# A change to a kernel

A Trainium2 kernel in raw Bass. Each change is traced through the code before it is run; then its result is given, and at the end why.

## The inputs

From the reference program:

~~~python
kernel_name = 'mk_seq_preln_d2_jaxref_r4_c357a1'
~~~

The reference program's inputs, by name, type and shape:

~~~text
L0_attn_x: float32 [4, 1024, 256]
L0_attn_Wp: float32 [256, 256]
L0_attn_bp: float32 [256]
L0_attn_Wq: float32 [256, 256]
L0_attn_bq: float32 [256]
L0_attn_Wk: float32 [256, 256]
L0_attn_bk: float32 [256]
L0_attn_Wv: float32 [256, 256]
L0_attn_bv: float32 [256]
L0_attn_Wo: float32 [256, 256]
L0_attn_bo: float32 [256]
L0_ffn_router_w: float32 [256, 8]
L0_ffn_router_b: float32 [8]
L0_ffn_expert_up: float32 [8, 1024, 256]
L0_ffn_expert_down: float32 [8, 256, 1024]
L1_attn_Wq: float32 [1024, 256]
L1_attn_Wk: float32 [1024, 256]
L1_attn_Wv: float32 [1024, 256]
L1_attn_Wa: float32 [1024, 256]
L1_attn_ba: float32 [1024]
L1_attn_Wb: float32 [16, 256]
L1_attn_bb: float32 [16]
L1_attn_Wg: float32 [16, 256]
L1_attn_bg: float32 [16]
L1_attn_WaR: float32 [1024, 256]
L1_attn_baR: float32 [1024]
L1_attn_Wo: float32 [256, 1024]
L1_attn_ln_w: float32 [256]
L1_attn_ln_b: float32 [256]
L1_ffn_w_gate: float32 [704, 256]
L1_ffn_w_up: float32 [704, 256]
L1_ffn_w_down: float32 [256, 704]
~~~

## The kernel

This version passes the check below. Parts that the changes do not touch are left out, as marked.

~~~python
from contextlib import ExitStack
import numpy as np
import concourse.bass as bass
from concourse import mybir
ALU = mybir.AluOpType
ACT = mybir.ActivationFunctionType
F32 = mybir.dt.float32
BF16 = mybir.dt.bfloat16
U32 = mybir.dt.uint32
AX = mybir.AxisListType.X
P = 128
D = 256
KD = D // P
LN_EPS = 1e-5
class Chain:
    def __init__(self, eng, sem, per_trip=0):
        self.eng, self.sem, self.base, self.per_trip, self.n, self.trip = eng, sem, 0, per_trip, 0, None
    def enter(self, trip, per_trip):
        self.base += self.n
        self.n, self.trip, self.per_trip = 0, trip, per_trip
    def leave(self, trips):
        assert self.n == self.per_trip, (self.n, self.per_trip)
        self.base += trips * self.per_trip
        self.n, self.trip = 0, None
    def link(self, ins, apart=False):
        self.n += 1
        ins.then_inc(self.sem, 1)
        at = self.base + self.n
        at = at if self.trip is None else self.trip * self.per_trip + at
        if apart and self.trip is not None:
            wait_apart(self.eng, self.sem, at)
        else:
            self.eng.wait_ge(self.sem, at)
# ... lines 34 to 36 left out
class Scope:
    def __init__(self, nc, stack, tag):
        self.nc, self.stack, self.tag = nc, stack, tag
    def sb(self, name, shape, dt=F32):
        return self.stack.enter_context(self.nc.sbuf_tensor(f"{self.tag}_{name}", shape, dt))
    def psum(self, name, cols=512):
        return self.stack.enter_context(self.nc.psum_tensor(f"{self.tag}_{name}", [P, cols], F32))
    def sem(self, name):
        return self.stack.enter_context(self.nc.semaphore(f"{self.tag}_{name}"))
def rows(ap2, n):
    return ap2.partition_broadcast(P)
def local_attention(nc, x_in, consts, w, x_out, B, S, H):
    DH = D // H
    NT = S // P
    SW = S + 2
    TRIPS = NT * B // 2
    UN = 4
    TRIPS2 = NT * B // UN
    scale = DH ** -0.5
    with ExitStack() as stack:
        m = Scope(nc, stack, "la")
        ident = m.sb("ident", [P, P])
        mhalf = m.sb("mhalf", [P, 1])
# ... lines 60 to 64 left out
        st = m.sb("st", [P, 2, 6]); mv = m.sb("mv", [P, 2, 2]); ve = m.sb("ve", [P, 2, 1]); rstd = m.sb("rstd", [P, 2, 1])
# ... lines 66 to 73 left out
        loaded = m.sem("loaded"); x_loaded = [m.sem(f"x_loaded{i}") for i in range(2)]
        var_ready = m.sem("var_ready"); rstd_ready = m.sem("rstd_ready"); z_ready = m.sem("z_ready")
        zT_psum = m.sem("zT_psum"); zT_ready = m.sem("zT_ready"); xp_psum = m.sem("xp_psum"); xp_ready = m.sem("xp_ready")
# ... lines 77 to 85 left out
        def _(sp):
# ... lines 87 to 109 left out
        def _(pool):
# ... lines 111 to 116 left out
        def _(dve):
# ... lines 118 to 155 left out
            def result(i, u):
                dve.wait_ge(proj_psum, i * UN + (u + 1))
                dve.wait_ge(stored[u], i * 16)
                nc.vector.tensor_tensor(y[:, u, :], ps_o[u % 2][:, 0:D], xb[:, u, :], ALU.add).then_inc(y_ready, 1)
# ... lines 160 to 165 left out
        def _(act):
            act.wait_ge(loaded, 16 * LOADS)
            with act.Fori(0, B) as b:
                with act.Fori(0, NT // 2) as i:
                    for u in range(2):
                        n = b * NT + i * 2 + u
                        act.wait_ge(zT_psum, n + 1)
                        nc.scalar.copy(zT[:, u], ps_t[u][:, 0:D].rearrange("p (k t) -> p k t", k=KD)).then_inc(zT_ready, 1)
# ... lines 174 to 177 left out
            act.wait_ge(xp_ready, KD * NT * B)
            by_batch = xpT[:].rearrange("p k (b s) -> p k b s", b=B)
            nc.scalar.copy(by_batch[:, :, :, 0:1], by_batch[:, :, :, S:S + 1]).then_inc(halo_ready, 1)
            nc.scalar.copy(by_batch[:, :, :, S + 1:S + 2], by_batch[:, :, :, 1:2]).then_inc(halo_ready, 1)
            act.wait_ge(halo_ready, 2)
            def copy_qkv(t, u):
                act.wait_ge(kv_used, t * UN)
                for j in range(4):
                    act.wait_ge(qkv_psum, t * (4 * UN) + (4 * u + j + 1))
                    dst, src = (qraw[:, u, :], ps_q[:, 0:D]) if j == 0 else (kv[:, u, j - 1, :], ps_kv[j - 1][:])
                    nc.scalar.copy(dst, src).then_inc(kv_copied, 1)
# ... lines 189 to 191 left out
            def copy_oT(t, u):
                act.wait_ge(oT_psum, t * UN + (u + 1))
                nc.scalar.copy(oT[:, u], ps_t[u % 2][:, 0:D].rearrange("p (k t) -> p k t", k=KD)).then_inc(oT_ready, 1)
            with act.Fori(0, B) as b:
                with act.Fori(0, NT // UN) as i:
                    t = b * (NT // UN) + i
                    act.wait_ge(qkv_psum, t * (4 * UN))
                    for u in range(UN):
                        nc.scalar.copy(win[:, u], xpT[:, :, bass.ds(b * SW + i * (UN * P) + u * P, P + 2)]).then_inc(win_ready, 1)
# ... lines 201 to 204 left out
        def _(pe):
            pe.wait_ge(loaded, 16 * LOADS)
            with pe.Fori(0, TRIPS) as t:
                for u in range(2):
                    n = t * 2 + u
                    pe.wait_ge(z_ready, n + 1)
                    for k in range(KD):
                        ins = nc.tensor.transpose(ps_t[u][:, k * P:(k + 1) * P], z[:, u, k * P:(k + 1) * P], ident[:])
                    ins.then_inc(zT_psum, 1)
                    pe.wait_ge(zT_ready, n + 1)
# ... lines 215 to 220 left out
            pe.wait_ge(xp_ready, KD * NT * B)
# ... lines 222 to 229 left out
            def output(t, u):
# ... lines 231 to 235 left out
                pe.wait_ge(y_ready, t * UN + max(u - 1, 0))
# ... lines 237 to 242 left out
def mixture_of_experts(nc, x_in, consts, w, x_out, T, E, F):
    TT = 512
    ST = TT // P
    TRIPS = T // TT
    FB = F // P
    UPS = 3
    with ExitStack() as stack:
        m = Scope(nc, stack, "moe")
        ident = m.sb("ident", [P, P]); mhalf = m.sb("mhalf", [P, 1]); iota = m.sb("iota", [P, E])
# ... lines 252 to 254 left out
        st = m.sb("st", [P, ST, 6]); mv = m.sb("mv", [P, ST, 2]); ve = m.sb("ve", [P, ST]); rstd = m.sb("rstd", [P, ST])
# ... lines 256 to 262 left out
        loaded = m.sem("loaded"); w_loaded = [m.sem(f"w_loaded{e}") for e in range(E)]
        x_loaded = [m.sem(f"x_loaded{b}") for b in range(2)]; var_ready = m.sem("var_ready"); rstd_ready = m.sem("rstd_ready"); z_ready = m.sem("z_ready")
        zT_psum = m.sem("zT_psum"); zT_ready = m.sem("zT_ready"); logit_psum = m.sem("logit_psum"); shifted = m.sem("shifted")
        exp_ready = m.sem("exp_ready"); chain = m.sem("chain"); up_psum = m.sem("up_psum"); h_ready = m.sem("h_ready")
        down_psum = m.sem("down_psum"); added = m.sem("added"); stored = [m.sem(f"stored{b}") for b in range(2)]
# ... lines 268 to 277 left out
        def _(sp):
            for dst, src in ((ident[:], consts["ident"]), (mhalf[:], consts["mhalf"]), (iota[:], consts["iota8"].partition_broadcast(P)),
                             (rw[:], w["router_w"].rearrange("(k p) n -> p k n", p=P)), (rb[:], w["router_b"].partition_broadcast(P))):
                sp.dma_start(dst, src).then_inc(loaded, 16)
            def load_x(i, b):
                sp.dma_start(acc[:, b], x_in[bass.ds(i * TT, TT), :].rearrange("(s p) d -> p s d", p=P)).then_inc(x_loaded[b], 16)
            load_x(0, 0)
            for e in range(E):
                sp.dma_start(up[:, e], w["upT"][e].rearrange("(k p) f -> p k f", p=P)).then_inc(w_loaded[e], 16)
                sp.dma_start(down[:, e], w["downT"][e].rearrange("(k p) f -> p k f", p=P)).then_inc(w_loaded[e], 16)
            def tile(i, b, trip, last):
                if not last:
                    sp.wait_ge(stored[1 - b], (trip + b) * 16)
                    load_x(i + 1, 1 - b)
                sp.wait_ge(added, (i + 1) * (E * ST))
                sp.dma_start(x_out[bass.ds(i * TT, TT), :].rearrange("(s p) d -> p s d", p=P), acc[:, b]).then_inc(stored[b], 16)
            every_tile(sp, tile)
            for b in range(2):
                sp.wait_ge(stored[b], 16 * (TRIPS // 2))
        @block.gpsimd
        def _(pool):
            pool.wait_ge(loaded, 16 * LOADS)
            with pool.Fori(0, TRIPS) as i:
                pool.wait_ge(var_ready, i + 1)
                nc.gpsimd.tensor_tensor(rstd[:], ve[:], mhalf[:].to_broadcast([P, ST]), ALU.pow).then_inc(rstd_ready, 1)
        @block.vector
        def _(dve):
            c = Chain(dve, chain)
            dve.wait_ge(loaded, 16 * LOADS)
            def norm(i, b, trip):
                dve.wait_ge(x_loaded[b], trip * 16 + 16)
                for s in range(ST):
                    ins = nc.vector.bn_stats(st[:, s, :], acc[:, b, s, :])
                c.link(ins, apart=True)
                for s in range(ST):
                    ins = nc.vector.bn_aggr(mv[:, s, :], st[:, s, :])
                c.link(ins)
                nc.vector.tensor_scalar(ve[:], mv[:, :, 1], LN_EPS, None, ALU.add).then_inc(var_ready, 1)
                dve.wait_ge(rstd_ready, i + 1)
                for s in range(ST):
                    nc.vector.tensor_scalar(z[:, s, :], acc[:, b, s, :], mv[:, s, 0:1], rstd[:, s:s + 1], ALU.subtract, ALU.mult).then_inc(z_ready, 1)
            def shift(i):
# ... lines 320 to 323 left out
                nc.vector.tensor_tensor(lm[:], lg[:], sm[:].unsqueeze(2).to_broadcast([P, ST, E]), ALU.subtract).then_inc(shifted, 1)
# ... lines 325 to 338 left out
            def tile(i, b, trip, last):
                for e in range(E):
# ... lines 341 to 347 left out
                    for s in range(ST):
# ... lines 349 to 351 left out
                        nc.vector.scalar_tensor_tensor(acc[:, b, s, :], ps_dn[s][:, 0:D], comb[:, b, s, e:e + 1], acc[:, b, s, :],
                                                       ALU.mult, ALU.add).then_inc(added, 1)
# ... lines 354 to 364 left out
        def _(act):
            def copy_zT(i, b):
                for k in range(KD):
                    act.wait_ge(zT_psum, i * KD + (k + 1))
                    nc.scalar.copy(zT[:, b, k, :], ps_t[:]).then_inc(zT_ready, 1)
# ... lines 370 to 372 left out
            def tile(i, b, trip, last):
                for e in range(E):
# ... lines 375 to 380 left out
                    for f in range(FB):
                        act.wait_ge(up_psum, i * (E * FB) + (e * FB + f + 1))
                        nc.scalar.activation(hT[e % 2][:, f, :], ps_up[(e * FB + f) % UPS][:], ACT.Gelu).then_inc(h_ready, 1)
# ... lines 384 to 387 left out
        def _(pe):
            pe.wait_ge(loaded, 16 * LOADS)
            def up_products(i, b, e):
                pe.wait_ge(w_loaded[e], 32)
                for f in range(FB):
                    n = e * FB + f
                    pe.wait_ge(h_ready, i * (E * FB) + max(n - UPS + 1, 0))
# ... lines 395 to 398 left out
            def down_products(i, e):
                pe.wait_ge(h_ready, i * (E * FB) + (e + 1) * FB)
# ... lines 401 to 406 left out
            def transposes(i):
                pe.wait_ge(shifted, i)
                for k in range(KD):
                    if k > 0:
                        pe.wait_ge(zT_ready, i * KD + k)
                    for s in range(ST):
                        pe.wait_ge(z_ready, i * ST + (s + 1))
                        ins = nc.tensor.transpose(ps_t[:, s * P:(s + 1) * P], z[:, s, k * P:(k + 1) * P], ident[:])
                    ins.then_inc(zT_psum, 1)
            def logits(i, b):
                pe.wait_ge(zT_ready, (i + 1) * KD)
# ... lines 418 to 435 left out
C = 32
HG = 4
def delta_consts():
# ... lines 439 to 445 left out
    nb = P // C
# ... lines 447 to 456 left out
def delta_attention(nc, x_in, consts, w, x_out, B, S, H, DH):
    DI = H * DH
# ... lines 459 to 462 left out
    with ExitStack() as stack:
        m = Scope(nc, stack, "da")
        ident = m.sb("ident", [P, P]); mhalf = m.sb("mhalf", [P, 1])
# ... lines 466 to 469 left out
        st = m.sb("st", [P, 2, 6]); mv = m.sb("mv", [P, 2, 2]); ve = m.sb("ve", [P, 2]); rstd = m.sb("rstd", [P, 2])
        e = m.sb("e", [P, 2, DI])
        sp = m.sb("sp", [P, 2, DI])
# ... lines 473 to 489 left out
        (loaded, x_loaded, var_ready, rstd_ready, z_ready, xn_ready, xT_psum, xT_ready, proj_psum, a_ready, k_ready, sq_ready, ss_ready, kinv_ready,
# ... lines 491 to 493 left out
         out_psum, out_ready, stored, xz_ready) = [m.sem(n) for n in names]
# ... lines 495 to 519 left out
        def _(sp_):
            rows_ = lambda a: a.partition_broadcast(P)
# ... lines 522 to 527 left out
            for dst, src in loads:
                sp_.dma_start(dst, src).then_inc(loaded, 16)
            def load_x(i):
                for b in range(B):
                    sp_.dma_start(x[b * C:(b + 1) * C, :], chunk_rows(x_in, i, b)).then_inc(x_loaded, 16)
            def chunk(i, last):
# ... lines 534 to 537 left out
                for b in range(B):
                    sp_.dma_start(chunk_rows(x_out, i, b), y[b * C:(b + 1) * C, :]).then_inc(stored, 16)
            load_x(0)
            every_chunk(sp_, chunk)
            sp_.wait_ge(stored, 16 * B * NCH)
        @block.gpsimd
        def _(pool):
            pool.wait_ge(loaded, 16 * LOADS)
            def norms(i):
                for n in range(2):
                    pool.wait_ge(var_ready, i * 2 + (n + 1))
                    nc.gpsimd.tensor_tensor(rstd[:, n:n + 1], ve[:, n:n + 1], mhalf[:], ALU.pow).then_inc(rstd_ready, 1)
            def chunk(i, last):
                pool.wait_ge(z_ready, i + 1)
                pool.wait_ge(out_ready, i)
                nc.gpsimd.tensor_tensor(xz[:], x[:], z[:], ALU.add).then_inc(xz_ready, 1)
                pool.wait_ge(ss_ready, i + 1)
                nc.gpsimd.tensor_tensor(kinv[:], ssm[:], mhalf[:].to_broadcast([P, H]), ALU.pow).then_inc(kinv_ready, 1)
# ... lines 556 to 558 left out
                nc.gpsimd.tensor_tensor(per_head(bv), per_head(v[:]), over_head(sig[:, 0:H]), ALU.mult).then_inc(bv_ready, 1)
                pool.wait_ge(q_ready, i + 1)
                for rec in range(2):
                    pool.wait_ge(g_ready, i * 4 + 2 * rec + 1)
                    pool.wait_ge(qp_ready, i * 2 + rec)
                    nc.gpsimd.tensor_tensor(Qp[rec][:], q[:], eG[:, rec], ALU.mult).then_inc(qp_ready, 1)
                nc.gpsimd.tensor_tensor(decay[:], fac[:, :, :, 0, :], prev_end[:], ALU.mult).then_inc(decay_ready, 1)
                pool.wait_ge(decay_ready, i + 1)
                pool.wait_ge(r_updated, i * NG)
                for rec in range(2):
                    st_ = M[:, rec].rearrange("p a b c -> p (a b) c")
                    nc.gpsimd.tensor_tensor(st_, st_, decay[:, rec].rearrange("p a b -> p (a b)").unsqueeze(2).to_broadcast([P, NHP * B, DH]), ALU.mult).then_inc(state_scaled, 1)
# ... lines 571 to 578 left out
        def _(dve):
# ... lines 580 to 583 left out
            dve.wait_ge(loaded, 16 * LOADS)
            flat = lambda a: a.rearrange("p q j c -> p (q j c)")
            def gram_mask(i, g, rec):
# ... lines 587 to 594 left out
                nc.vector.tensor_tensor(db[:, rec, 0, :, :, 1, :], nn[:, rec], eye[:].unsqueeze(1).unsqueeze(1).to_broadcast([P, 2, HJ, C]), ALU.add).then_inc(gram_ready, 1)
            def powers(i, g, lvl, rec):
                dve.wait_ge(dbl_psum, dbl_at(i, g, lvl, rec))
                out = power_ps[rec]
                if lvl > 0:
                    last = lvl == LEVELS - 1
                    ins = nc.vector.tensor_tensor(nn[:, rec] if last else db[:, rec, lvl % 2, :, :, 1, :], db[:, rec, (lvl - 1) % 2, :, :, 1, :], out[:, :, :, 1, :], ALU.add)
                    if last:
                        c.link(ins)
                        nc.vector.transpose(TT[:, rec, g % 2], nn[:, rec]).then_inc(y_ready, 1)
                        return
                nc.vector.tensor_copy(db[:, rec, lvl % 2, :, :, 0, :], out[:, :, :, 0, :])
                nc.vector.transpose(dbT[:, rec], out[:, :, :, 0, :]).then_inc(y_ready, 1)
            def add_bv(i, g):
                dve.wait_ge(w_psum, once(i, g))
                nc.vector.tensor_tensor(W[:, 0], wu_ps[:, :, 0], by_head(bv[:, g * GW:(g + 1) * GW]), ALU.add).then_inc(w_ready, 1)
            def clipped(i, g):
# ... lines 612 to 616 left out
                nc.vector.tensor_tensor(W[:, 1], wu_ps[:, :, 1], r[:], ALU.add).then_inc(wr_ready, 1)
            def update(i, g, rec):
                dve.wait_ge((ds_psum, dr_psum)[rec], once(i, g))
                st_ = M[:, rec, 2 * g:2 * g + 2].rearrange("p a b c -> p (a b c)")
                nc.vector.tensor_tensor(st_, pair[0][:, rec * 512:(rec + 1) * 512], st_, ALU.add).then_inc((s_updated, r_updated)[rec], 1)
            def layer_norms(i, step):
                def variance(n, src):
                    c.link(nc.vector.bn_stats(st[:, n], src[:]), apart=True)
                    c.link(nc.vector.bn_aggr(mv[:, n], st[:, n]))
                    nc.vector.tensor_scalar(ve[:, n:n + 1], mv[:, n, 1:2], LN_EPS, None, ALU.add).then_inc(var_ready, 1)
                if step == 0:
                    dve.wait_ge(x_loaded, i * (16 * B) + 16 * B)
                    variance(0, x)
                elif step == 1:
                    dve.wait_ge(rstd_ready, i * 2 + 1)
                    dve.wait_ge(xz_ready, i)
                    nc.vector.tensor_scalar(z[:], x[:], mv[:, 0, 0:1], rstd[:, 0:1], ALU.subtract, ALU.mult).then_inc(z_ready, 1)
                    dve.wait_ge(z_ready, i + 1)
                    variance(1, z)
                else:
                    dve.wait_ge(rstd_ready, i * 2 + 2)
# ... lines 638 to 640 left out
                    nc.vector.tensor_tensor(xn[:], xn[:], lnb[:], ALU.add).then_inc(xn_ready, 1)
            def chunk(i, last):
                for rec in range(2):
                    dve.wait_ge(proj_psum, i * 9 + (rec + 1))
                    nc.vector.tensor_tensor(sp[:, rec], pair[rec][:], ba[:, rec], ALU.add).then_inc(a_ready, 1)
# ... lines 646 to 649 left out
                nc.vector.tensor_tensor(bg[:], pair[3][:, 256:256 + 2 * H], bbg[:], ALU.add).then_inc(bg_ready, 1)
# ... lines 651 to 654 left out
                nc.vector.tensor_scalar(nsig[:], sig[:], -1.0, None, ALU.mult).then_inc(sig_ready, 1)
# ... lines 656 to 663 left out
                for rec in range(2):
                    dve.wait_ge(g_ready, i * 4 + 2 * rec + 1)
                    c.link(nc.vector.tensor_tensor(tmp[:], eG[:, rec], k[:], ALU.mult))
                    nc.vector.tensor_tensor(per_head(Kb[:, rec]), per_head(tmp[:]), over_head(nsig[:, rec * H:(rec + 1) * H]), ALU.mult).then_inc(kb_ready, 1)
# ... lines 668 to 670 left out
                    nc.vector.tensor_tensor(Km[:, rec], eGn[:, rec], k[:], ALU.mult).then_inc(km_ready, 1)
# ... lines 672 to 693 left out
                dve.wait_ge(stored, i * (16 * B))
                nc.vector.tensor_tensor(y[:], pair[1][:, 0:D], xz[:], ALU.add).then_inc(out_ready, 1)
            for step in range(3):
                layer_norms(0, step)
            with dve.Fori(0, NCH - 1) as i:
                c.enter(i, 40)
                chunk(i, False)
                c.leave(NCH - 1)
            chunk(NCH - 1, True)
        @block.scalar
        def _(act):
            def copy_u(i, g, rec):
                act.wait_ge((u_psum, ur_psum)[rec], once(i, g))
                for b in range(B):
                    ins = nc.scalar.copy(U[b * C:(b + 1) * C, rec, :, :, b, :], wu_ps[b * C:(b + 1) * C, :, 2 + rec])
                ins.then_inc((u_ready, ur_ready)[rec], 1)
            def copy_xT(i):
                act.wait_ge(xT_psum, i + 1)
                nc.scalar.copy(xnT[:], pair[3][:, 0:D].rearrange("p (k t) -> p k t", k=KD)).then_inc(xT_ready, 1)
            def chunk(i, last):
                act.wait_ge(proj_psum, i * 9 + 3)
                nc.scalar.copy(k[:], pair[2][:]).then_inc(k_ready, 1)
# ... lines 716 to 718 left out
                for rec in range(2):
                    act.wait_ge(a_ready, i * 2 + (rec + 1))
                    nc.scalar.activation(e[:, rec], sp[:, rec], ACT.Exp, scale=-1.0).then_inc(e_ready, 1)
                for rec in range(2):
                    act.wait_ge(e_ready, i * 2 + (rec + 1))
                    nc.scalar.activation(sp[:, rec], e[:, rec], ACT.Ln, bias=1.0).then_inc(sp_ready, 1)
# ... lines 725 to 731 left out
                for n, dst in ((0, FS[:, :, 1, :]), (1, FS[:, :, 0, :]), (2, FK[:, 0]), (3, FS[:, :, 2, :]), (4, FR[:, :, 0, :]), (5, FK[:, 1]), (6, FR[:, :, 1, :])):
                    act.wait_ge(ft_psum, i * 7 + (n + 1))
                    nc.scalar.copy(dst, pair[n % 4][:].rearrange("p (h t) -> p h t", t=P)).then_inc(ft_act, 1)
                for s in range(NG):
# ... lines 736 to 738 left out
                    nc.scalar.copy(by_head(o[:, s * GW:(s + 1) * GW]), po_ps[:, :, 1]).then_inc(o_ready, 1)
                act.wait_ge(oT_psum, i + 1)
                nc.scalar.copy(oT, pair[0][:].rearrange("p (h t) -> p h t", t=P)).then_inc(oT_ready, 1)
                if not last:
                    copy_xT(i + 1)
            act.wait_ge(loaded, 16 * LOADS)
# ... lines 745 to 747 left out
        def _(pe):
            mm = nc.tensor.matmul
            apart = lambda sem, at: wait_apart(pe, sem, at)
# ... lines 751 to 760 left out
            def double(i, g, lvl, rec):
                if lvl == 0:
                    apart(gram_ready, gram_at(i, g, rec))
                    apart(y_ready, i * (10 * NG) + 10 * g)
                else:
                    apart(y_ready, y_at(i, g, lvl - 1, rec))
# ... lines 767 to 775 left out
            def state_w(i, g, rec):
                if rec == 0:
                    apart(ur_ready, i * NG + g)
                else:
                    apart(u_ready, once(i, g))
# ... lines 781 to 786 left out
            def state_parts(i, g, rec):
                apart(o_ready, i * NG + g)
# ... lines 789 to 795 left out
            def solve(i, g, rec):
                apart((w_ready, wr_ready)[rec], once(i, g))
                apart(y_ready, y_at(i, g, LEVELS - 1, rec))
# ... lines 799 to 802 left out
            def inner_parts(i, g, rec):
                apart((u_ready, ur_ready)[rec], once(i, g))
# ... lines 805 to 811 left out
            def state_update(i, g, rec):
                for q_ in range(2):
                    for j in range(HJ):
                        col = (g * HG + 2 * j + q_) * DH
                        ins = mm(pair[0][feat(q_), rec * 512 + j * B * DH:rec * 512 + (j + 1) * B * DH], Km[:, rec, col:col + DH],
# ... lines 817 to 823 left out
            def transpose_x(i):
                pe.wait_ge(xn_ready, i + 1)
                for kk in range(KD):
                    ins = nc.tensor.transpose(pair[3][:, kk * P:(kk + 1) * P], xn[:, kk * P:(kk + 1) * P], ident[:])
                ins.then_inc(xT_psum, 1)
            def chunk(i, last):
# ... lines 830 to 843 left out
                for rec in range(2):
                    pe.wait_ge(sp_ready, i * 2 + (rec + 1))
                    for half in range(2):
                        ins = mm(pair[2 + rec][:, half * 512:(half + 1) * 512], cum[:], sp[:, rec, half * 512:(half + 1) * 512], start=True, stop=True)
                    ins.then_inc(proj_psum, 1)
                pe.wait_ge(q_ready, i + 1)
                for rec in range(2):
                    for hp in range(NHP):
                        ins = mm(pair[0][:, rec * 512 + hp * 2 * B:rec * 512 + (hp + 1) * 2 * B], sp[:, rec, hp * P:(hp + 1) * P], ends[:], start=True, stop=True)
                ins.then_inc(proj_psum, 1)
                for n, (src, ready) in enumerate((
# ... lines 855 to 858 left out
                    for sem, at in ready:
                        pe.wait_ge(sem, at)
                    for hp in range(NHP):
                        ins = nc.tensor.transpose(pair[n % 4][:, hp * P:(hp + 1) * P], src[:, hp * P:(hp + 1) * P], ident[:])
                    ins.then_inc(ft_psum, 1)
                pe.wait_ge(ft_act, i * 7 + 7)
                for slot in range(NG + 1):
                    g, s = slot, slot - 1
                    if slot == 1:
                        apart(state_scaled, i * 2 + 2)
                    for what in ORDER:
                        if what[0] in "GD":
                            if g >= NG:
                                continue
                            if what[0] == "D":
                                double(i, g, what[1], what[2])
                                continue
                            apart(*((r_updated, i * NG + max(s, 0)) if what[1] == 0 else (mask_done, gram_at(i, g, 0))))
                            gram(i, g, what[1])
                        elif s >= 0:
                            rec = int(what[1])
                            if what[0] == "S" and rec == 0:
                                apart(mask_done, gram_at(i, min(g, NG - 1), 1))
                            {"W": state_w, "V": state_parts, "U": solve, "I": inner_parts, "S": state_update}[what[0]](i, s, rec)
                pe.wait_ge(r_updated, (i + 1) * NG)
                pe.wait_ge(o_ready, (i + 1) * NG)
                for hp in range(NHP):
                    ins = nc.tensor.transpose(pair[0][:, hp * P:(hp + 1) * P], o[:, hp * P:(hp + 1) * P], ident[:])
                ins.then_inc(oT_psum, 1)
                if not last:
                    transpose_x(i + 1)
                pe.wait_ge(oT_ready, i + 1)
                for hp in range(NHP):
                    ins = mm(pair[1][:, 0:D], oT[:, hp, :], wo[:, hp, :], start=(hp == 0), stop=(hp == NHP - 1))
                ins.then_inc(out_psum, 1)
            pe.wait_ge(loaded, 16 * LOADS)
            transpose_x(0)
# ... lines 896 to 927 stand in the diff
                n = min(P, I - r * P)
                items.append((w[name][r * P:r * P + n, :], n, D, [guT[j][:, k, r * P:r * P + n] for k in range(KD)]))
# ... lines 930 to 935 stand in the diff
            for dst, src in ((ident[:], consts["ident"]), (mhalf[:], consts["mhalf"])):
# ... lines 937 to 1066 stand in the diff
            for n, (_, rows_, cols, dst) in enumerate(items):
                pe.wait_ge(w_quantised, n + 1)
                pe.wait_ge(wT_ready, n)
                for k in range(len(dst)):
                    width = min(P, cols - k * P)
                    ins = nc.tensor.transpose(ps_h[k // 4][0:width, (k % 4) * P:(k % 4) * P + rows_],
# ... lines 1073 to 1111 stand in the diff
    T = B * S
    streams = [nc.dram_tensor(f"stream{i}", (T, D), F32).ap() for i in range(3)]
    consts = {n: a[n] for n in ("ident", "mhalf", "iota8", "cum", "ends", "mask", "eye")}
    local_attention(nc, a["x"], consts, {n: a["L0_" + n] for n in ("WpT", "WqT", "WkvT", "WoT", "bp", "bq", "bk", "bv", "bo")}, streams[0], B, S, 16)
    mixture_of_experts(nc, streams[0], consts, {n: a[n] for n in ("router_w", "router_b", "upT", "downT")}, streams[1], T, 8, 1024)
    delta_attention(nc, streams[1], consts, {n: a["L1_" + n] for n in ("WaT", "WaRT", "WkT", "WqT", "WvT", "WbgT", "WoT", "ba", "baR", "bbg", "ln_w", "ln_b")},
                    streams[2], B, S, 16, 64)
    fp4_feed_forward(nc, streams[2], consts, {n: a[n] for n in ("w_gate", "w_up", "w_down")}, out.rearrange("b s d -> (b s) d"), T, 704)
def kernel(**inputs):
    import concourse.bacc as _bacc
    from concourse.bass_utils import run_bass_kernel_spmd as _run
    g = {n: np.asarray(v) for n, v in inputs.items()}
    t = lambda n: g[n].T
    arrays = {
        "x": g["L0_attn_x"],
        "L0_WpT": t("L0_attn_Wp"), "L0_WqT": t("L0_attn_Wq"), "L0_WkvT": np.concatenate([t("L0_attn_Wk"), t("L0_attn_Wv")], axis=1), "L0_WoT": t("L0_attn_Wo"),
        "L0_bp": g["L0_attn_bp"].reshape(KD, P).T, "L0_bq": g["L0_attn_bq"], "L0_bk": g["L0_attn_bk"], "L0_bv": g["L0_attn_bv"], "L0_bo": g["L0_attn_bo"],
        "router_w": g["L0_ffn_router_w"], "router_b": g["L0_ffn_router_b"],
        "upT": g["L0_ffn_expert_up"].transpose(0, 2, 1), "downT": g["L0_ffn_expert_down"].transpose(0, 2, 1),
        "L1_WaT": t("L1_attn_Wa"), "L1_WaRT": t("L1_attn_WaR"), "L1_WkT": t("L1_attn_Wk"), "L1_WqT": t("L1_attn_Wq"), "L1_WvT": t("L1_attn_Wv"),
        "L1_WbgT": np.concatenate([t("L1_attn_Wb"), t("L1_attn_Wg")], axis=1), "L1_WoT": t("L1_attn_Wo"),
        "L1_ba": g["L1_attn_ba"], "L1_baR": g["L1_attn_baR"], "L1_bbg": np.concatenate([g["L1_attn_bb"], g["L1_attn_bg"]]),
        "L1_ln_w": g["L1_attn_ln_w"], "L1_ln_b": g["L1_attn_ln_b"],
        "w_gate": g["L1_ffn_w_gate"], "w_up": g["L1_ffn_w_up"], "w_down": g["L1_ffn_w_down"],
        "ident": np.eye(P, dtype=np.float32), "mhalf": np.full((P, 1), -0.5, np.float32), "iota8": np.arange(8, dtype=np.float32),
# ... lines 1137 to 1140 left out
    for name, array in arrays.items():
# ... lines 1142 to 1147 left out
~~~

## The check

Each version is built for the chip and then run in the instruction-level simulator with its race detector on. The run must end, and the outputs must be finite and agree with the reference within bounds. A version can fail by a data race, a semaphore race, a deadlock, NaN or inf, wrong values, a read of memory that it has not written, or a refusal by the build. The simulator fills memory that was never written with NaN and refuses most reads of bytes that still belong to an earlier tile.

## Change 1, to the kernel above

~~~diff
--- before.py
+++ after.py
@@ -896,32 +896,36 @@
             every_chunk(pe, chunk)
 FP4_BLOCK = 16
 FP4_MAX = 6.0
+EXPONENT = 0x7F800000
+TIES_DOWN = 1.0 - 2.0 ** -23
+HALF_STEP = 1.5 * 2.0 ** 22
 def fp4_feed_forward(nc, x_in, consts, w, x_out, T, I):
     IC = -(-I // P)
     HI = I // 2
     NT = T // P
     UN = 4
     TRIPS = NT // UN
+    WIDE = UN * D
     with ExitStack() as stack:
         m = Scope(nc, stack, "ff")
         ident = m.sb("ident", [P, P]); mhalf = m.sb("mhalf", [P, 1])
         guT = [m.sb(f"guT{j}", [P, KD, I]) for j in range(2)]
         downT = m.sb("downT", [P, IC, D])
-        x = m.sb("x", [P, UN, D]); y = m.sb("y", [P, UN, D]); z = m.sb("z", [P, UN, D]); zqT = m.sb("zqT", [P, UN, KD, P])
-        st = m.sb("st", [P, UN, 6]); mv = m.sb("mv", [P, UN, 2]); ve = m.sb("ve", [P, UN, 1]); rstd = m.sb("rstd", [P, UN, 1])
-        raw = m.sb("raw", [P, UN, I]); mag = m.sb("mag", [P, UN, I]); sgn = m.sb("sgn", [P, UN, I])
-        ratio = m.sb("ratio", [P, I]); level = m.sb("level", [P, I]); above = m.sb("above", [P, I]); qz = m.sb("qz", [P, UN, D]); qh = m.sb("qh", [P, UN, I])
-        amax = m.sb("amax", [P, I // FP4_BLOCK]); scl = m.sb("scl", [P, I // FP4_BLOCK]); inv = m.sb("inv", [P, I // FP4_BLOCK])
-        silu = m.sb("silu", [P, UN, I]); hqT = m.sb("hqT", [P, UN, IC, P])
+        x = m.sb("x", [P, 2, UN, D]); y = m.sb("y", [P, UN, D]); z = m.sb("z", [P, UN, D]); qz = m.sb("qz", [P, UN, D])
+        zqT = m.sb("zqT", [P, 2, UN, KD, P])
+        st = m.sb("st", [P, UN, 6]); mv = m.sb("mv", [P, UN, 2]); ve = m.sb("ve", [P, UN]); rstd = m.sb("rstd", [P, UN])
+        raw = m.sb("raw", [P, 2, I]); h = m.sb("h", [P, 2, I]); qh = m.sb("qh", [P, 2, I]); silu = m.sb("silu", [P, 2, I])
+        ratio = m.sb("ratio", [P, WIDE]); expo = m.sb("expo", [P, WIDE]); magic = m.sb("magic", [P, WIDE]); level = m.sb("level", [P, WIDE])
+        amax = m.sb("amax", [P, WIDE // FP4_BLOCK]); scl = m.sb("scl", [P, WIDE // FP4_BLOCK]); inv = m.sb("inv", [P, WIDE // FP4_BLOCK])
+        hqT = m.sb("hqT", [P, 2, IC, P])
         ps_z = m.psum("ps_z"); ps_h = [m.psum(f"ps_h{i}") for i in range(2)]
         ps_g = [m.psum(f"ps_g{i}") for i in range(2)]; ps_u = [m.psum(f"ps_u{i}") for i in range(2)]; ps_y = m.psum("ps_y")
-        loaded = m.sem("loaded"); w_loaded = [m.sem(f"w_loaded{i}") for i in range(2)]; w_signs = m.sem("w_signs"); w_quantised = m.sem("w_quantised")
+        loaded = m.sem("loaded"); w_loaded = [m.sem(f"w_loaded{i}") for i in range(2)]; w_read = m.sem("w_read"); w_quantised = m.sem("w_quantised")
         wT_psum = m.sem("wT_psum"); wT_ready = m.sem("wT_ready"); chain = m.sem("chain")
-        x_loaded = [m.sem(f"x_loaded{i}") for i in range(UN)]; var_ready = m.sem("var_ready"); rstd_ready = m.sem("rstd_ready")
-        z_ready = m.sem("z_ready"); z_signs = m.sem("z_signs"); qz_ready = m.sem("qz_ready"); zT_psum = m.sem("zT_psum")
-        zT_ready = m.sem("zT_ready"); gu_psum = m.sem("gu_psum"); silu_ready = m.sem("silu_ready"); h_ready = m.sem("h_ready")
-        h_signs = m.sem("h_signs"); qh_ready = m.sem("qh_ready"); hT_psum = m.sem("hT_psum"); hT_ready = m.sem("hT_ready")
-        y_psum = m.sem("y_psum"); y_ready = m.sem("y_ready"); stored = [m.sem(f"stored{i}") for i in range(UN)]
+        x_loaded = [m.sem(f"x_loaded{i}") for i in range(2)]; var_ready = m.sem("var_ready"); rstd_ready = m.sem("rstd_ready")
+        qz_ready = m.sem("qz_ready"); zT_psum = m.sem("zT_psum"); zT_ready = m.sem("zT_ready")
+        gu_psum = m.sem("gu_psum"); silu_ready = m.sem("silu_ready"); h_ready = m.sem("h_ready"); qh_ready = m.sem("qh_ready")
+        hT_psum = m.sem("hT_psum"); hT_ready = m.sem("hT_ready"); y_psum = m.sem("y_psum"); y_ready = m.sem("y_ready"); stored = m.sem("stored")
         items = []
         for j, name in enumerate(("w_gate", "w_up")):
             for r in range(IC):
@@ -930,6 +934,7 @@
         for r in range(KD):
             items.append((w["w_down"][r * P:(r + 1) * P, :], P, I,
                           [downT[0:min(P, I - k * P), k, r * P:(r + 1) * P] for k in range(IC)]))
+        trip_rows = lambda a, t: a[t * (UN * P):(t + 1) * (UN * P), :].rearrange("(u p) d -> p u d", p=P)
         block = stack.enter_context(nc.Block())
         @block.sync
         def _(sp):
@@ -937,130 +942,136 @@
                 sp.dma_start(dst, src).then_inc(loaded, 16)
             for n, (src, rows_, cols, _) in enumerate(items):
                 if n >= 2:
-                    sp.wait_ge(w_signs, n - 1)
+                    sp.wait_ge(w_read, n - 1)
                 sp.dma_start(raw[0:rows_, n % 2, 0:cols], src).then_inc(w_loaded[n % 2], 16)
-            def load_x(i, u):
-                sp.dma_start(x[:, u, :], x_in[bass.ds(i * (UN * P) + u * P, P), :]).then_inc(x_loaded[u], 16)
-            def store_y(i, u):
-                sp.wait_ge(y_ready, i * UN + (u + 1))
-                sp.dma_start(x_out[bass.ds(i * (UN * P) + u * P, P), :], y[:, u, :]).then_inc(stored[u], 16)
-            for u in range(UN):
-                load_x(0, u)
-            with sp.Fori(0, TRIPS - 1) as i:
+                if n == 3:
+                    sp.dma_start(x[:, 0], trip_rows(x_in, 0)).then_inc(x_loaded[0], 16)
+            for t in range(TRIPS):
+                if t + 1 < TRIPS:
+                    if t > 0:
+                        sp.wait_ge(y_ready, t * UN)
+                    sp.dma_start(x[:, (t + 1) % 2], trip_rows(x_in, t + 1)).then_inc(x_loaded[(t + 1) % 2], 16)
                 for u in range(UN):
-                    store_y(i, u)
-                    load_x(i + 1, u)
-            for u in range(UN):
-                store_y(TRIPS - 1, u)
-            for u in range(UN):
-                sp.wait_ge(stored[u], 16 * TRIPS)
+                    sp.wait_ge(y_ready, t * UN + u + 1)
+                    sp.dma_start(x_out[(t * UN + u) * P:(t * UN + u + 1) * P, :], y[:, u, :]).then_inc(stored, 16)
+            sp.wait_ge(stored, 16 * NT)
         @block.gpsimd
         def _(pool):
             pool.wait_ge(loaded, 32)
-            with pool.Fori(0, TRIPS) as i:
-                for u in range(UN):
-                    pool.wait_ge(var_ready, i * UN + (u + 1))
-                    nc.gpsimd.tensor_tensor(rstd[:, u, :], ve[:, u, :], mhalf[:], ALU.pow).then_inc(rstd_ready, 1)
+            for t in range(TRIPS):
+                pool.wait_ge(var_ready, t + 1)
+                nc.gpsimd.tensor_tensor(rstd[:], ve[:], mhalf[:].to_broadcast([P, UN]), ALU.pow).then_inc(rstd_ready, 1)
         @block.vector
         def _(dve):
             c = Chain(dve, chain)
-            def fp4(n, cols, magnitude, sign, out, done):
+            def fp4(n, cols, src, out, done, after_read=None):
                 nb = cols // FP4_BLOCK
                 blocks = lambda a: a.rearrange("p (b e) -> p b e", e=FP4_BLOCK)
                 per_block = lambda a: a[0:n, 0:nb].unsqueeze(2).to_broadcast([n, nb, FP4_BLOCK])
-                r, l, a = ratio[0:n, 0:cols], level[0:n, 0:cols], above[0:n, 0:cols]
-                c.link(nc.vector.tensor_reduce(amax[0:n, 0:nb], blocks(magnitude), AX, ALU.max))
+                r, e, mg, l = ratio[0:n, 0:cols], expo[0:n, 0:cols], magic[0:n, 0:cols], level[0:n, 0:cols]
+                c.link(nc.vector.tensor_reduce(amax[0:n, 0:nb], blocks(src), AX, ALU.max, apply_absolute_value=True))
                 c.link(nc.vector.tensor_scalar(scl[0:n, 0:nb], amax[0:n, 0:nb], 1.0 / FP4_MAX, 1e-12, ALU.mult, ALU.max))
                 c.link(nc.vector.reciprocal(inv[0:n, 0:nb], scl[0:n, 0:nb]))
-                c.link(nc.vector.tensor_tensor(blocks(r), blocks(magnitude), per_block(inv), ALU.mult))
-                nc.vector.tensor_scalar(a, r, 0.25, None, ALU.is_gt)
-                c.link(nc.vector.tensor_scalar(l, r, 5.0, 2.0, ALU.is_gt, ALU.mult))
-                for at in (3.5, 2.5):
-                    c.link(nc.vector.scalar_tensor_tensor(l, r, at, l, ALU.is_gt, ALU.add))
-                c.link(nc.vector.scalar_tensor_tensor(l, l, 2.0, a, ALU.mult, ALU.add))
-                for at in (1.75, 1.25, 0.75):
-                    c.link(nc.vector.scalar_tensor_tensor(l, r, at, l, ALU.is_gt, ALU.add))
-                c.link(nc.vector.scalar_tensor_tensor(blocks(l), blocks(l), 0.5, per_block(scl), ALU.mult, ALU.mult))
-                nc.vector.tensor_tensor(out, l, sign, ALU.mult).then_inc(done, 1)
-            QL = 12
-            for n, (_, rows_, cols, _) in enumerate(items):
-                dve.wait_ge(w_signs, n + 1)
-                if n >= 2:
-                    dve.wait_ge(wT_psum, n - 1)
-                fp4(rows_, cols, mag[0:rows_, n % 2, 0:cols], sgn[0:rows_, n % 2, 0:cols], qh[0:rows_, n % 2, 0:cols], w_quantised)
-            def norm(i):
+                ins = nc.vector.scalar_tensor_tensor(blocks(r), blocks(src), TIES_DOWN, per_block(inv), ALU.mult, ALU.mult)
+                c.link(ins)
+                c.link(nc.vector.tensor_scalar(e.bitcast(U32), r.bitcast(U32), EXPONENT, None, ALU.bitwise_and))
+                c.link(nc.vector.tensor_scalar(mg, e, 1.0, HALF_STEP, ALU.max, ALU.mult))
+                c.link(nc.vector.tensor_tensor(l, r, mg, ALU.add))
+                c.link(nc.vector.tensor_tensor(l, l, mg, ALU.subtract))
+                nc.vector.tensor_tensor(blocks(out), blocks(l), per_block(scl), ALU.mult).then_inc(done, 1)
+            def norm(t):
+                b = t % 2
+                dve.wait_ge(x_loaded[b], 16 * (t // 2 + 1))
                 for u in range(UN):
-                    dve.wait_ge(x_loaded[u], i * 16 + 16)
-                    ins = nc.vector.bn_stats(st[:, u, :], x[:, u, :])
-                c.link(ins, apart=True)
+                    ins = nc.vector.bn_stats(st[:, u, :], x[:, b, u, :])
+                c.link(ins)
                 for u in range(UN):
                     ins = nc.vector.bn_aggr(mv[:, u, :], st[:, u, :])
                 c.link(ins)
+                nc.vector.tensor_scalar(ve[:], mv[:, :, 1], LN_EPS, None, ALU.add).then_inc(var_ready, 1)
+            def round_z(t):
+                dve.wait_ge(rstd_ready, t + 1)
                 for u in range(UN):
-                    nc.vector.tensor_scalar(ve[:, u, :], mv[:, u, 1:2], LN_EPS, None, ALU.add).then_inc(var_ready, 1)
-                for u in range(UN):
-                    dve.wait_ge(rstd_ready, i * UN + (u + 1))
-                    nc.vector.tensor_scalar(z[:, u, :], x[:, u, :], mv[:, u, 0:1], rstd[:, u, :], ALU.subtract, ALU.mult).then_inc(z_ready, 1)
-            def round_z(i, u):
-                dve.wait_ge(z_signs, i * UN + (u + 1))
-                fp4(P, D, mag[:, u, 0:D], sgn[:, u, 0:D], qz[:, u, :], qz_ready)
-            def hidden(i, u):
-                dve.wait_ge(silu_ready, i * UN + (u + 1))
+                    ins = nc.vector.tensor_scalar(z[:, u, :], x[:, t % 2, u, :], mv[:, u, 0:1], rstd[:, u:u + 1], ALU.subtract, ALU.mult)
+                c.link(ins)
+                if t > 0:
+                    dve.wait_ge(zT_psum, t * 2)
+                fp4(P, WIDE, z[:].rearrange("p u d -> p (u d)"), qz[:].rearrange("p u d -> p (u d)"), qz_ready)
+            def hidden(n):
                 for j in range(2):
-                    nc.vector.tensor_tensor(raw[:, u, j * HI:(j + 1) * HI], silu[:, u, j * HI:(j + 1) * HI], ps_u[j][:, 0:HI], ALU.mult).then_inc(h_ready, 1)
-            def round_h(i, u):
-                dve.wait_ge(h_signs, i * UN + (u + 1))
-                fp4(P, I, mag[:, u, :], sgn[:, u, :], qh[:, u, :], qh_ready)
-            def result(i, u):
-                dve.wait_ge(y_psum, i * UN + (u + 1))
-                dve.wait_ge(stored[u], i * 16)
-                nc.vector.tensor_tensor(y[:, u, :], ps_y[:, 0:D], x[:, u, :], ALU.add).then_inc(y_ready, 1)
-            with dve.Fori(0, TRIPS) as i:
-                c.enter(i, 2 + 2 * UN * QL)
-                norm(i)
-                for step, u in ((round_z, 0), (round_z, 1), (hidden, 0), (round_z, 2), (round_h, 0), (hidden, 1), (round_z, 3), (round_h, 1),
-                                (result, 0), (hidden, 2), (round_h, 2), (result, 1), (hidden, 3), (round_h, 3), (result, 2), (result, 3)):
-                    step(i, u)
-                c.leave(TRIPS)
+                    dve.wait_ge(silu_ready, n * 2 + j + 1)
+                    ins = nc.vector.tensor_tensor(h[:, n % 2, j * HI:(j + 1) * HI], silu[:, n % 2, j * HI:(j + 1) * HI], ps_u[j][:, 0:HI], ALU.mult)
+                    ins.then_inc(h_ready, 1)
+                dve.wait_ge(h_ready, n * 2 + 2)
+            def round_h(n):
+                if n >= 2:
+                    dve.wait_ge(hT_psum, n - 1)
+                fp4(P, I, h[:, n % 2, :], qh[:, n % 2, :], qh_ready)
+            def result(n):
+                t, u = divmod(n, UN)
+                dve.wait_ge(y_psum, n + 1)
+                if t > 0:
+                    dve.wait_ge(stored, 16 * (n - UN + 1))
+                nc.vector.tensor_tensor(y[:, u, :], ps_y[:, 0:D], x[:, t % 2, u, :], ALU.add).then_inc(y_ready, 1)
+            for n, (_, rows_, cols, _) in enumerate(items):
+                dve.wait_ge(w_loaded[n % 2], 16 * (n // 2 + 1))
+                if n >= 2:
+                    dve.wait_ge(wT_psum, n - 1)
+                fp4(rows_, cols, raw[0:rows_, n % 2, 0:cols], qh[0:rows_, n % 2, 0:cols], w_quantised)
+                dve.wait_ge(w_quantised, n + 1)
+                dve.sem_inc(w_read, 1)
+            norm(0)
+            round_z(0)
+            for n in range(NT):
+                t, u = divmod(n, UN)
+                if n == 0:
+                    dve.wait_ge(wT_psum, len(items))
+                hidden(n)
+                if u == 1 and t + 1 < TRIPS:
+                    norm(t + 1)
+                round_h(n)
+                if n >= 2:
+                    result(n - 2)
+                if u == 2 and t + 1 < TRIPS:
+                    round_z(t + 1)
+            result(NT - 2)
+            result(NT - 1)
         @block.scalar
         def _(act):
             for n, (_, rows_, cols, dst) in enumerate(items):
-                act.wait_ge(w_loaded[n % 2], 16 * (n // 2 + 1))
-                if n >= 2:
-                    act.wait_ge(w_quantised, n - 1)
-                nc.scalar.activation(mag[0:rows_, n % 2, 0:cols], raw[0:rows_, n % 2, 0:cols], ACT.Abs)
-                nc.scalar.activation(sgn[0:rows_, n % 2, 0:cols], raw[0:rows_, n % 2, 0:cols], ACT.Sign).then_inc(w_signs, 1)
                 act.wait_ge(wT_psum, n + 1)
                 for k, d in enumerate(dst):
                     ins = nc.scalar.copy(d, ps_h[k // 4][0:d.shape[0], (k % 4) * P:(k % 4) * P + rows_])
                 ins.then_inc(wT_ready, 1)
-            def signs_z(i, u):
-                act.wait_ge(z_ready, i * UN + (u + 1))
-                nc.scalar.activation(mag[:, u, 0:D], z[:, u, :], ACT.Abs)
-                nc.scalar.activation(sgn[:, u, 0:D], z[:, u, :], ACT.Sign).then_inc(z_signs, 1)
-            def copy_zT(i, u):
-                act.wait_ge(zT_psum, i * UN + (u + 1))
-                nc.scalar.copy(zqT[:, u], ps_z[:, 0:D].rearrange("p (k t) -> p k t", k=KD)).then_inc(zT_ready, 1)
-            def silus(i, u):
-                act.wait_ge(gu_psum, i * UN + (u + 1))
+            def copy_zT(t, p):
+                act.wait_ge(zT_psum, t * 2 + p + 1)
+                if t >= 2:
+                    act.wait_ge(gu_psum, 2 * (t - 1) * UN)
+                nc.scalar.copy(zqT[:, t % 2, 2 * p:2 * p + 2].rearrange("p u k t -> p (u k t)"), ps_z[:]).then_inc(zT_ready, 1)
+            def silus(n):
+                if n >= 2:
+                    act.wait_ge(h_ready, 2 * n - 2)
                 for j in range(2):
-                    ins = nc.scalar.activation(silu[:, u, j * HI:(j + 1) * HI], ps_g[j][:, 0:HI], ACT.Silu)
-                ins.then_inc(silu_ready, 1)
-            def signs_h(i, u):
-                act.wait_ge(h_ready, (i * UN + (u + 1)) * 2)
-                nc.scalar.activation(mag[:, u, :], raw[:, u, :], ACT.Abs)
-                nc.scalar.activation(sgn[:, u, :], raw[:, u, :], ACT.Sign).then_inc(h_signs, 1)
-            def copy_hT(i, u):
-                act.wait_ge(hT_psum, i * UN + (u + 1))
-                nc.scalar.copy(hqT[:, u, 0:4, :], ps_h[0][:].rearrange("p (k t) -> p k t", k=4))
-                nc.scalar.copy(hqT[:, u, 4, :], ps_h[1][:, 0:P])
-                nc.scalar.copy(hqT[0:I - 5 * P, u, 5, :], ps_h[1][0:I - 5 * P, P:2 * P]).then_inc(hT_ready, 1)
-            with act.Fori(0, TRIPS) as i:
-                for u in range(UN):
-                    signs_z(i, u)
-                for step, u in ((copy_zT, 0), (copy_zT, 1), (silus, 0), (signs_h, 0), (copy_zT, 2), (silus, 1), (signs_h, 1), (copy_hT, 0),
-                                (silus, 2), (copy_zT, 3), (signs_h, 2), (copy_hT, 1), (silus, 3), (signs_h, 3), (copy_hT, 2), (copy_hT, 3)):
-                    step(i, u)
+                    act.wait_ge(gu_psum, n * 2 + j + 1)
+                    nc.scalar.activation(silu[:, n % 2, j * HI:(j + 1) * HI], ps_g[j][:, 0:HI], ACT.Silu).then_inc(silu_ready, 1)
+            def copy_hT(n):
+                act.wait_ge(hT_psum, n + 1)
+                if n >= 2:
+                    act.wait_ge(y_psum, n - 1)
+                nc.scalar.copy(hqT[:, n % 2, 0:4, :], ps_h[0][:].rearrange("p (k t) -> p k t", k=4))
+                nc.scalar.copy(hqT[:, n % 2, 4, :], ps_h[1][:, 0:P])
+                nc.scalar.copy(hqT[0:I - 5 * P, n % 2, 5, :], ps_h[1][0:I - 5 * P, P:2 * P]).then_inc(hT_ready, 1)
+            for p in range(2):
+                copy_zT(0, p)
+            for n in range(NT):
+                t, u = divmod(n, UN)
+                silus(n)
+                if n >= 1:
+                    copy_hT(n - 1)
+                if u == 3 and t + 1 < TRIPS:
+                    for p in range(2):
+                        copy_zT(t + 1, p)
+            copy_hT(NT - 1)
         @block.tensor
         def _(pe):
             pe.wait_ge(loaded, 32)
@@ -1073,39 +1084,54 @@
                                               qh[0:rows_, n % 2, k * P:k * P + width], ident[0:rows_, 0:rows_])
                 ins.then_inc(wT_psum, 1)
             pe.wait_ge(wT_ready, len(items))
-            def transpose_z(i, u):
-                pe.wait_ge(qz_ready, i * UN + (u + 1))
-                pe.wait_ge(zT_ready, i * UN + u)
-                for k in range(KD):
-                    ins = nc.tensor.transpose(ps_z[:, k * P:(k + 1) * P], qz[:, u, k * P:(k + 1) * P], ident[:])
-                ins.then_inc(zT_psum, 1)
-            def gate_up(i, u):
-                pe.wait_ge(zT_ready, i * UN + (u + 1))
-                pe.wait_ge(h_ready, (i * UN + u) * 2)
+            def transpose_z(t):
+                for p in range(2):
+                    pe.wait_ge(qz_ready, t + 1)
+                    pe.wait_ge(zT_ready, t * 2 + p)
+                    for u in (2 * p, 2 * p + 1):
+                        for k in range(KD):
+                            col = ((u - 2 * p) * KD + k) * P
+                            ins = nc.tensor.transpose(ps_z[:, col:col + P], qz[:, u, k * P:(k + 1) * P], ident[:])
+                    ins.then_inc(zT_psum, 1)
+            def gate_up(n):
+                t, u = divmod(n, UN)
+                pe.wait_ge(zT_ready, t * 2 + u // 2 + 1)
                 for j in range(2):
+                    if n >= 1:
+                        pe.wait_ge(h_ready, (n - 1) * 2 + j + 1)
                     for g, bank in ((0, ps_g[j]), (1, ps_u[j])):
                         for k in range(KD):
-                            ins = nc.tensor.matmul(bank[:, 0:HI], zqT[:, u, k, :], guT[g][:, k, j * HI:(j + 1) * HI],
+                            ins = nc.tensor.matmul(bank[:, 0:HI], zqT[:, t % 2, u, k, :], guT[g][:, k, j * HI:(j + 1) * HI],
                                                    start=(k == 0), stop=(k == KD - 1))
-                ins.then_inc(gu_psum, 1)
-            def transpose_h(i, u):
-                pe.wait_ge(qh_ready, i * UN + (u + 1))
+                    ins.then_inc(gu_psum, 1)
+            def transpose_h(n):
+                pe.wait_ge(qh_ready, n + 1)
+                if n >= 1:
+                    pe.wait_ge(hT_ready, n)
                 for k in range(IC):
                     width = min(P, I - k * P)
-                    ins = nc.tensor.transpose(ps_h[k // 4][0:width, (k % 4) * P:(k % 4 + 1) * P], qh[:, u, k * P:k * P + width], ident[:])
+                    ins = nc.tensor.transpose(ps_h[k // 4][0:width, (k % 4) * P:(k % 4 + 1) * P], qh[:, n % 2, k * P:k * P + width], ident[:])
                 ins.then_inc(hT_psum, 1)
-            def down(i, u):
-                pe.wait_ge(hT_ready, i * UN + (u + 1))
-                pe.wait_ge(y_ready, i * UN + u)
+            def down(n):
+                pe.wait_ge(hT_ready, n + 1)
+                if n >= 1:
+                    pe.wait_ge(y_ready, n)
                 for k in range(IC):
                     width = min(P, I - k * P)
-                    ins = nc.tensor.matmul(ps_y[:, 0:D], hqT[0:width, u, k, :], downT[0:width, k, :], start=(k == 0), stop=(k == IC - 1))
+                    ins = nc.tensor.matmul(ps_y[:, 0:D], hqT[0:width, n % 2, k, :], downT[0:width, k, :], start=(k == 0), stop=(k == IC - 1))
                 ins.then_inc(y_psum, 1)
-            with pe.Fori(0, TRIPS) as i:
-                for step, u in ((transpose_z, 0), (gate_up, 0), (transpose_z, 1), (gate_up, 1), (transpose_z, 2), (transpose_h, 0), (down, 0),
-                                (gate_up, 2), (transpose_z, 3), (transpose_h, 1), (down, 1), (gate_up, 3),
-                                (transpose_h, 2), (down, 2), (transpose_h, 3), (down, 3)):
-                    step(i, u)
+            transpose_z(0)
+            for n in range(NT):
+                t, u = divmod(n, UN)
+                gate_up(n)
+                if n >= 1:
+                    transpose_h(n - 1)
+                if u == 3 and t + 1 < TRIPS:
+                    transpose_z(t + 1)
+                if n >= 1:
+                    down(n - 1)
+            transpose_h(NT - 1)
+            down(NT - 1)
 _OUT = (4, 1024, 256)
 def build(nc, a, out):
     B, S, _ = _OUT
~~~

### Trace

1. The hunks, in order.
 - Constants `EXPONENT`, `TIES_DOWN`, `HALF_STEP` and `WIDE` = 4*256 = 1024 are added.
 - SBUF: `x` and `zqT` get two trip slots; `raw`, `h`, `qh`, `silu`, `hqT` get two row-tile slots; `mag`, `sgn`, `above` go; `expo` and `magic` come.
 - Semaphores: `w_signs` becomes `w_read`; `x_loaded` becomes two; `stored` becomes one; `z_ready`, `z_signs`, `h_signs` go.
 - SP: hardware loops become Python loops; x is loaded a trip at a time, y stored a row tile at a time.
 - Pool: one `pow` per trip over [P, 4].
 - DVE: `fp4` is rewritten with exponent masking and magic addition; `norm`, `round_z`, `hidden`, `round_h`, `result` are rescheduled.
 - ACT: abs and sign passes go; copies and silus are reordered.
 - PE: two row tiles share one `ps_z` bank; the schedule is rewritten.

2. Sizes. T = 4*1024 = 4096, so NT = 32, UN = 4, TRIPS = 8. PSUM is `ps_z` 1, `ps_h` 2, `ps_g` 2, `ps_u` 2, `ps_y` 1: eight banks of 2 KiB, which is all eight. The SBUF tiles of this scope come to roughly 92 KiB per partition, far under the limit the Trainium skill gives.

3. Does the new rounding compute the same levels? `e` keeps only exponent bits, so the sign is dropped. For |r| in [2,4) `mg` = 1.5*2^23, with unit 1; in [4,8) unit 2; below 2, unit 0.5. These are the spacings of the levels. A tie such as 5.0 becomes just under 5 through `TIES_DOWN` and goes to 4, as the old strict `is_gt` did. A ratio 6.0 falls slightly below 6 and still rounds to 6. Adding and subtracting `mg` are separate instructions through fp32 memory, with a `c.link` between them. The sign survives in `r`. This closes.

4. Weight phase. Can `raw` slot n % 2 be overwritten early? SP issues item n after `sp.wait_ge(w_read, n - 1)`, and DVE executes `dve.sem_inc(w_read, 1)` only after `dve.wait_ge(w_quantised, n + 1)`. For item 2, `w_read` = 1 means item 0 was fully processed. Only one load per `w_loaded` semaphore is in flight. `qh` reuse waits `wT_psum` n-1. PE waits `wT_ready` n before rewriting `ps_h`. All closed.

5. First trip. `norm(0)` waits `x_loaded[0]` >= 16, given by the load issued at item 3. Pool gives `rstd_ready` 1, `round_z(0)` gives `qz_ready` 1, PE transposes two pairs into `ps_z`, the second after `zT_ready` 1, and ACT copies both. `gate_up(0)` and `silus(0)` follow. `hidden(0)`, `round_h(0)` give `h_ready` 2, `qh_ready` 1. At n = 1 DVE runs `hidden(1)`, then `norm(1)`, which waits `x_loaded[1]` >= 16. SP at t = 0 issues that load with no `y_ready` wait because `if t > 0` is false. So trip 0 proceeds.

6. Results in trip 0. DVE calls `result(n - 2)` at the end of iteration n: `result(0)` at n = 2, `result(1)` at n = 3, `result(2)` at n = 4. PE's `down(0)` stands at n = 1 and needs `hT_ready` 1, from ACT's `copy_hT(0)` at n = 1. `down(1)` at n = 2 needs `y_ready` 1, from `result(0)` at DVE's n = 2, which itself needs only `y_psum` 1. No cycle there. `round_z(1)` at n = 2 gives `qz_ready` 2; PE's `transpose_z(1)` at n = 3 and ACT's `copy_zT(1, p)` at n = 3 follow it. `gate_up(4)` and `gate_up(5)` then have `zT_ready` 3.

7. Trip 1, u = 1, that is n = 5. Does `norm(2)` get its x? The order on DVE is:
 - `hidden(5)`;
 - `if u == 1 and t + 1 < TRIPS:` `norm(2)`;
 - `round_h(5)`;
 - `result(3)`.
 In `norm(2)`, b = 0 and the wait is `dve.wait_ge(x_loaded[b], 16 * (t // 2 + 1))` = 32. Trip 0's load gave 16. The other 16 must come from the trip 2 load.

8. Who issues the trip 2 load? SP in its loop at t = 1 executes `sp.wait_ge(y_ready, t * UN)` = 4 and only then `sp.dma_start(x[:, (t + 1) % 2], ...)`. Even earlier, its t = 0 store loop waits `y_ready` 1, 2, 3, 4, so it must see 4 in any case. `y_ready` is incremented only in `result`. By step 6, DVE before `norm(2)` has run `result(0)`, `result(1)`, `result(2)`: the value is 3. The fourth increment is `result(3)`, which stands after `norm(2)` in DVE's own instruction stream.

9. Could another path supply either increment? `x_loaded[0]` is touched by SP only, at trips 0, 2, 4, 6. `y_ready` comes from DVE only. A wait in the DVE stream blocks what follows it in program order. So DVE waits for `x_loaded[0]` = 32 with 16 present, and SP waits for `y_ready` = 4 with 3 present. No timing can change this: the cycle is closed on every run. TRIPS = 8 makes t = 1 a real iteration with `t + 1 < TRIPS`.

10. The shared `stored` semaphore. `result(4)` waits `stored` >= 16 while stores 0 to 3 may all be in flight. The Trainium skill's DMA page warns that DMAs in flight on one semaphore can fill a count for one another, and completion is not FIFO. So this wait could be met by store 1's increments while store 0 still reads `y[:, 0]`. The old code had one semaphore per slot. Is it met first? `result(4)` is called at n = 6, after the blocked point at n = 5, so DVE never reaches it.

11. Remaining places. `gate_up(n)` reuses `ps_g[j]`, `ps_u[j]` after `h_ready` (n-1)*2+j+1, and that multiply follows the silu read by `silu_ready`. `hqT` reuse waits `y_psum` n-1; `zqT` slot reuse waits `gu_psum` 2*(t-1)*4, which is every product of trip t-2. `rstd` is rewritten by Pool only after `var_ready` t+1, behind the linked z reads. These close. Pool's `pow` touches SBUF only.

12. Weighing. The certain fault is the ring of DVE's `norm(2)`, SP's `y_ready` 4 and DVE's `result(3)`, met in the second trip. The `stored` ambiguity is real but lies behind it. The forecast is a hang: the run stops with DVE on `x_loaded[0]` and SP on `y_ready`.

Verdict before the run: it deadlocks (chance of passing: 3 in 100).

### Result

The version deadlocked.

~~~text
DeadlockException: Deadlock detected!
simulate(): machine quiescent with 49 timeline(s) still parked — deadlock:
  core 0 I-10244: parked on SemWait { wait: SyncWait { sync_type: semaphore, id: 244, ant_name: Some("ff_y_ready"), wait_mode: sem_ge_imm, wait_value: Some(4), wait_reg: None }, receive_overhead_ns: 0 }
  core 0 I-10322: parked on SemWait { wait: SyncWait { sync_type: semaphore, id: 232, ant_name: Some("ff_var_ready"), wait_mode: sem_ge_imm, wait_value: Some(3), wait_reg: None }, receive_overhead_ns: 35 }
  core 0 I-10824: parked on SemWait { wait: SyncWait { sync_type: semaphore, id: 230, ant_name: Some("ff_x_loaded0"), wait_mode: sem_ge_imm, wait_value: Some(32), wait_reg: None }, receive_overhead_ns: 7 }
[cut]
~~~

## Trying a fix

Steps 7 to 9 found it: I-10824 is DVE's `norm(2)` wait for `ff_x_loaded0` 32, I-10244 is SP's `ff_y_ready` 4, and I-10322 is Pool's `ff_var_ready` 3, downstream. The rest is cut. `result(n - 2)` must precede `norm`; step 10's shared `stored` also needs slot semaphores.

~~~diff
--- before.py
+++ after.py
@@ -926,5 +926,5 @@
         qz_ready = m.sem("qz_ready"); zT_psum = m.sem("zT_psum"); zT_ready = m.sem("zT_ready")
         gu_psum = m.sem("gu_psum"); silu_ready = m.sem("silu_ready"); h_ready = m.sem("h_ready"); qh_ready = m.sem("qh_ready")
-        hT_psum = m.sem("hT_psum"); hT_ready = m.sem("hT_ready"); y_psum = m.sem("y_psum"); y_ready = m.sem("y_ready"); stored = m.sem("stored")
+        hT_psum = m.sem("hT_psum"); hT_ready = m.sem("hT_ready"); y_psum = m.sem("y_psum"); y_ready = m.sem("y_ready"); stored = [m.sem(f"stored{i}") for i in range(UN)]
         items = []
         for j, name in enumerate(("w_gate", "w_up")):
@@ -954,6 +954,7 @@
                 for u in range(UN):
                     sp.wait_ge(y_ready, t * UN + u + 1)
-                    sp.dma_start(x_out[(t * UN + u) * P:(t * UN + u + 1) * P, :], y[:, u, :]).then_inc(stored, 16)
-            sp.wait_ge(stored, 16 * NT)
+                    sp.dma_start(x_out[(t * UN + u) * P:(t * UN + u + 1) * P, :], y[:, u, :]).then_inc(stored[u], 16)
+            for u in range(UN):
+                sp.wait_ge(stored[u], 16 * TRIPS)
         @block.gpsimd
         def _(pool):
@@ -1012,5 +1013,5 @@
                 dve.wait_ge(y_psum, n + 1)
                 if t > 0:
-                    dve.wait_ge(stored, 16 * (n - UN + 1))
+                    dve.wait_ge(stored[u], 16 * t)
                 nc.vector.tensor_tensor(y[:, u, :], ps_y[:, 0:D], x[:, t % 2, u, :], ALU.add).then_inc(y_ready, 1)
             for n, (_, rows_, cols, _) in enumerate(items):
@@ -1028,9 +1029,9 @@
                     dve.wait_ge(wT_psum, len(items))
                 hidden(n)
-                if u == 1 and t + 1 < TRIPS:
-                    norm(t + 1)
                 round_h(n)
                 if n >= 2:
                     result(n - 2)
+                if u == 1 and t + 1 < TRIPS:
+                    norm(t + 1)
                 if u == 2 and t + 1 < TRIPS:
                     round_z(t + 1)
~~~

At n = 4t + 1, `result(4t - 1)` now raises `y_ready` to 4t before `norm(t + 1)` waits, so SP can issue the load; `round_z(t + 1)` still follows one iteration later. Each `stored[u]` has one store in flight, and its count before reuse is 16t. Three semaphores are added, still fewer than before the change. The remaining risk is a race or wrong rounding that the deadlock hid; the traced waits make that unlikely. Chance of passing: 88 in 100.

The patched version passed the check.

The run confirms that the patched version ends with right values; it was not run on a chip. The patch cures the fault. The try's "must precede `norm`" holds for two `x` slots; a third slot alone would not free the load, because SP's stores of trip 0, which wait for `y_ready` up to 4, stand ahead of the trip 2 load; SP would also have to issue that load before those waits. In the patch `norm(t + 1)` follows `result(4t - 1)` directly, so DVE has no work between that result and its wait for the load. The `stored[u]` hunks were not tested alone.

## Why change 1 failed

The rule comes from the code: a load must not wait for an increment that its consumer makes only after waiting for that load. Before the change, `norm(i)` opened a trip after all results of the previous one, and each row tile had its own `x_loaded[u]` and `stored[u]`. The cycle lies in the program's own waits, so a chip would hang too (not run).

The trace in hindsight. Steps 7 to 9 decided the verdict and hold. The deciding lines are printed, so nothing rested on a guess.

Step 10's second fault, the shared `stored` count, was not reached by the run, so its effect is not run. The Trainium skill's DMA page supports it: two DMAs in flight on one semaphore can fill the count for each other. The patched version does not have it: it uses `stored[u]` with `16 * t`. It passed the check with step 3's rounding in place, so the outputs agree with the reference within bounds.

To carry over. When a change moves the next trip's first use ahead of the current schedule's last results of the previous trip, count, at that point in the consumer's own program order, each semaphore on which the issuing engine waits ahead of the prefetch, waits for stores included. A two-slot buffer freed only by those results closes a cycle.
